# A change to a kernel

A Trainium2 kernel in raw Bass. Each change is traced through the code before it is run; then its result is given, and at the end why.

## The inputs

From the reference program:

~~~python
kernel_name = 'mk_seq_postln_d2_jaxref_r8_93d863'
~~~

The reference program's inputs, by name, type and shape:

~~~text
L0_attn_x: float32 [16, 512, 128]
L0_attn_Wq: float32 [128, 128]
L0_attn_Wk: float32 [128, 128]
L0_attn_Wv: float32 [256, 128]
L0_attn_Wg: float32 [256, 128]
L0_attn_Wo: float32 [128, 256]
L0_attn_g_norm_w: float32 [64]
L0_ffn_router_kernel_DE: float32 [128, 8]
L0_ffn_kernel_gating_EDF: float32 [8, 128, 256]
L0_ffn_kernel_up_EDF: float32 [8, 128, 256]
L0_ffn_kernel_down_EFD: float32 [8, 256, 128]
L1_attn_Wq: float32 [8, 16, 16]
L1_attn_Wk: float32 [8, 16, 16]
L1_attn_Wv: float32 [8, 16, 16]
L1_attn_W1: float32 [128, 128]
L1_attn_W2: float32 [128, 128]
L1_attn_gn_w: float32 [128]
L1_attn_gn_b: float32 [128]
L1_ffn_Wg: float32 [128, 8]
L1_ffn_W1: float32 [8, 128, 512]
L1_ffn_W3: float32 [8, 128, 512]
L1_ffn_W2: float32 [8, 512, 128]
~~~

## The kernel

This version passes the check below. Parts that the changes do not touch are left out, as marked.

~~~python
import concourse.bass as bass
from concourse import mybir
from contextlib import ExitStack
P = 128
SEQS, T, D = 16, 512, 128
CH = T // P
TILES = SEQS * CH
TOKENS = SEQS * T
E, TOPK = 8, 2
ROWS = 256
STEPS = TOKENS * TOPK // ROWS + E - 1
EARLY = 11
# ... lines 13 to 19 left out
WIDE = D + 2
# ... lines 21 to 45 left out
def wait_count(eng, sem, n):
    if isinstance(n, int) and n <= 0:
        return
    eng.wait_ge(sem, n)
# ... lines 50 to 73 left out
def build(nc, x, x_T, w_proj, wo, gnorm, rope, router0, gate0, up0, down0,
# ... lines 75 to 82 left out
    with whole:
        def keep(name, shape, dt=F32):
            return whole.enter_context(nc.sbuf_tensor(name, shape, dt))
        c_ident = keep("c_ident", [P, P])
# ... lines 87 to 230 left out
        class Router:
            def __init__(self, name, sb, sem, w_router, keep_logits):
# ... lines 233 to 252 left out
                self.xT_there = sem(name + "_xT_there")
# ... lines 254 to 269 left out
            def transposes(self, pe, bank, xb, t):
                for c in range(CH):
                    last = nc.tensor.transpose(bank[:, c * P:(c + 1) * P], xb[:, c, :], c_ident[:])
                last.then_inc(self.tp, 1)
            def logits_mm(self, pe, bank, t):
                pe.wait_ge(self.xT_there, t.n + 1)
# ... lines 276 to 379 left out
        class SplitTables:
            def __init__(self, sb, over, sem, first, second, groups=2):
# ... lines 382 to 395 left out
                self.ex, self.exc, self.before, self.rowf = (row(n, STEPS) for n in ("ex", "exc", "before", "rowf"))
# ... lines 397 to 419 left out
            def first(self, dve):
# ... lines 421 to 436 left out
                L(nc.vector.tensor_reduce(self.before[:, k], past_n, AX.X, ALU.add))
                L(nc.vector.tensor_tensor(rowf, c_steps[:, k], self.before[:, k], ALU.subtract))
# ... lines 439 to 470 left out
            def second_rows(self, dve):
# ... lines 472 to 477 left out
                L(nc.vector.tensor_reduce(self.before[:, k], past_n, AX.X, ALU.add))
                nc.vector.scalar_tensor_tensor(exc, over_e, -float(E), ex, ALU.mult, ALU.add)
                L(nc.vector.scalar_tensor_tensor(rowf, c_steps[:, 0:n], float(ROWS), self.before[:, k], ALU.mult, ALU.add))
# ... lines 481 to 483 left out
        def first_layer():
            ph = ExitStack()
            with ph:
# ... lines 487 to 535 left out
                xg = [over(f"e_xg{i}", [P, ROWS // P, WIDE], "sT", skip=1056 * i) for i in range(4)]
# ... lines 537 to 559 left out
                q_ev, k_ev, v_ev, g_ev = sem("q_ev"), sem("k_ev"), sem("v_ev"), sem("g_ev")
                qr_there, kT_there = sem("qr_there"), sem("kT_there")
                kt_mm, kt_ev = sem("kt_mm"), sem("kt_ev")
                sc_mm, sT_there = sem("sc_mm"), sem("sT_there")
# ... lines 564 to 567 left out
                y_mm, r_there, x1_there, x1_kept = sem("y_mm"), sem("r_there"), sem("x1_there"), sem("x1_kept")
# ... lines 569 to 573 left out
                e_ld = [sem(f"e_ld{i}") for i in range(4)]
                e_st = st_sems[0]
                e_x_mm, e_x_hi_there, e_x_ev = sem("e_x_mm"), sem("e_x_hi_there"), sem("e_x_ev")
# ... lines 577 to 594 left out
                def tp_bank(n):
                    return bank(n, psum[4], psum[0])
# ... lines 597 to 602 left out
                def before(n):
                    return n if n < ALONE else n - 1
# ... lines 605 to 611 left out
                def _(sp):
# ... lines 613 to 616 left out
                    def body(ts):
# ... lines 618 to 620 left out
                        if isinstance(ts[0].n, int) and ts[0].n == 0:
                            sp.dma_start(w_raw[:], w_proj).then_inc(s_wp, 16)
                            sp.dma_start(c_ident[:], ident).then_inc(s_id, 16)
# ... lines 624 to 635 left out
                    def load_tile(n):
# ... lines 637 to 646 left out
                        wait_count(sp, e_x_ev, n - 3)
                        row = sp.value_load(t_row[0:1, n:n + 1], min_val=0, max_val=E * REGION + (SPARE - E - 1) * ROWS)
                        sp.dma_start(xg[n % 4][:], scattered[bass.ds(row, ROWS), :].rearrange("(p r) d -> p r d", p=P)
                                     ).then_inc(e_ld[n % 4], 16)
# ... lines 651 to 656 left out
                        load_tile(n)
                        if n == ALONE + 16:
                            sp.wait_ge(g_mm, SEQS)
                            for to, source in zip(early, early_from):
                                sp.dma_start(to[:], source).then_inc(s_early, 16)
                        if n == EARLY_STEPS + 13:
                            for i in range(4):
                                sp.wait_ge(e_st[i], SENT * ((EARLY_STEPS + 3 - i) // 4))
                            for t in first_two:
                                comb.load(sp, t)
                @block.gpsimd
                def _(pool):
                    nc.gpsimd.memset(c_half[:], -0.5).then_inc(s_cset, 1)
                    nc.gpsimd.memset(c_ones[:], 1.0).then_inc(s_cset, 1)
                    nc.gpsimd.memset(c_zero[:], 0).then_inc(s_cset, 1)
                    nc.gpsimd.memset(w_r[:, E:], 0.0).then_inc(s_pad, 1)
                    router.clear_weights(pool)
                    pool.wait_ge(s_cset, 3)
                    pool.wait_ge(s_const, n_const)
                    def body(ts):
                        z, _, b, c, d, e, f = ts
                        if f and not (isinstance(f.n, int) and f.n >= SEQS - 5):
                            if b:
                                router.scatter_pair(pool, f, 2, sc_mm, b.n + 1)
                            else:
                                router.scatter_pair(pool, f, 2)
                            router.scatter_pair(pool, f, 3)
                        if d and b:
                            norm.power(pool, d)
                        if c and not (isinstance(c.n, int) and c.n >= BY_ROOT):
                            pool.wait_ge(ch_ss.sem, 2 * c.n + 2)
                            wait_count(pool, ogn_there, c.n)
                            nc.gpsimd.tensor_tensor(inv_rms[:], mse[:], c_half[:, 0:CH * H0], ALU.pow).then_inc(inv_there, 1)
                        if d and not b:
                            norm.power(pool, d)
                        if e:
                            router.scatter_pair(pool, e, 0)
                            if z:
                                router.scatter_pair(pool, e, 1, router.tp, d.n + 1)
                            else:
                                for q in range(1, 4):
                                    router.scatter_pair(pool, e, q)
                        if d:
                            router.put_places(pool, d)
                    run_steps(pool, first, last, SEQS, lags + [5, 6], body)
                    for n in range(STEPS):
                        pool.wait_ge(e_idx_there, n + 1)
                        pool.wait_ge(e_y_there, n + 1)
                        for i in range(ROWS // P):
                            nc.gpsimd.indirect_dma_start(
                                out=expert_out, out_offset=bass.IndirectOffsetOnAxis(ap=idx[n % 4][:, i:i + 1], axis=0),
                                in_=ysb[n % 4][:, i, :], in_offset=None).then_inc(e_st[n % 4], 16)
                        if n == EARLY_STEPS + 8:
                            comb.norm.set_up(pool)
                        if n == EARLY_STEPS + 13:
                            comb.norm.power(pool, first_two[0])
                        if n == EARLY_STEPS + 15:
                            pool.wait_ge(comb.norm.inv, 1)
                            comb.norm.power(pool, first_two[1])
                    for i in range(2):
                        pool.wait_ge(router.sent[i], SCATTERS * SEQS // 2)
                    for i in range(4):
                        pool.wait_ge(e_st[i], SENT * ((STEPS + 3 - i) // 4))
                @block.scalar
                def _(act):
                    def turned_logits(d):
                        act.wait_ge(lgT_mm, d.n + 1)
# ... lines 724 to 730 stand in the diff
                                act.wait_ge(q_ev, SEQS)
                                act.wait_ge(k_ev, SEQS)
                                act.wait_ge(g_mm, SEQS)
                            if b == SURE:
                                act.wait_ge(tables.there, 4)
                            wait_count(act, e_u_mm, b - 3)
                            e = act.value_load(t_ex[0:1, b:b + 1], min_val=0, max_val=E - 1)
                            nc.scalar.copy(e_w_hi[b % RING][:], w_gu[:, bass.ds(e, 1), :, 0:F0].rearrange(
                                "p o g f -> p (o g) f")).then_inc(e_w_hi_there, 1)
                            act.wait_ge(e_x_mm, b + 1)
                            nc.scalar.copy(e_x_hi[b % RING][:], tp_bank(b)[:, 0:ROWS]).then_inc(e_x_hi_there, 1)
                        if 0 <= c < STEPS:
                            if c == 0:
                                act.wait_ge(og_there, 2 * SEQS)
                            act.wait_ge(e_g_mm, c + 1)
                            wait_count(act, e_h_there, c - 1)
                            nc.scalar.activation(sgl[c % 2][:], gate_bank(c)[:].rearrange("p (k n) -> p k n", k=2),
                                                 ACT.Silu).then_inc(e_sg_there, 1)
                        if 0 <= d < STEPS:
                            act.wait_ge(e_y_mm, d + 1)
                            wait_count(act, e_st[d % 4], SENT * (d // 4))
                            act.wait_ge(e_at_there, d + 1)
                            nc.scalar.copy(idx[d % 4][:], at[:, d:d + 1, :].rearrange("p o r -> p (o r)")).then_inc(e_idx_there, 1)
                            nc.scalar.copy(ysb[d % 4][:], y_bank(d)[:, 0:ROWS].rearrange("p (r d) -> p r d", d=D)
                                           ).then_inc(e_y_there, 1)
                    def exp_piece():
                        act.wait_ge(s_lx, 1)
                        nc.scalar.activation(ex_l[:], ex_l[:], ACT.Exp)
                        nc.scalar.activation(p2[:], p2[:], ACT.Exp).then_inc(s_ex, 1)
                        nc.scalar.preload_act_table_set("silu_and_others")
                    def tanh_piece():
                        act.wait_ge(s_dif, 1)
                        nc.scalar.activation(thn[:], dif[:], ACT.Tanh, scale=0.5).then_inc(s_th, 1)
                    def sum_weights(pair):
                        act.wait_ge(s_wx0, 16 * 3 * E)
                        for k in range(2):
                            for f in range(FC):
                                last_f = nc.scalar.activation(c_out[:, k, f, :], w_dn[:, 2 * pair + k, f, :], ACT.Copy,
                                                              scale=-1.0 / D, accum_out=mean_w[:, 2 * pair + k, f:f + 1])
                        last_f.then_inc(e_summed, 1)
                    def centre_weights(pair):
                        act.wait_ge(e_summed, pair + 1)
                        for k in range(2):
                            for f in range(FC):
                                w = w_dn[:, 2 * pair + k, f, :]
                                last_f = nc.scalar.activation(w, w, ACT.Identity, bias=mean_w[:, 2 * pair + k, f:f + 1])
                        last_f.then_inc(e_centered, 1)
                    def body(s):
                        z, a, b, c, d = turns(s)
                        if not b:
                            for u in UNITS.get(s, ()):
                                unit(u)
                        if b:
                            act.wait_ge(kt_mm, b.n + 1)
                            nc.scalar.copy(kt[:], T1[:, 0:(CH - 1) * P].rearrange("p (c k) -> p c k", c=CH - 1)
                                           ).then_inc(kt_ev, 1)
                        if z:
                            act.wait_ge(s_x[z.odd], z.half * 16 + 16)
                            wait_count(act, g_mm, z.n - 1)
                            nc.scalar.copy(x_hi[z.odd][:], xT[z.odd][:]).then_inc(x_hi_there, 1)
                        if c and not b:
                            act.wait_ge(ogT_mm, c.n + 1)
                            nc.scalar.copy(ogT[:], TT).then_inc(ogT_ev, 1)
                        if d:
                            wait_count(act, router.sent[d.odd], SCATTERS * d.half)
                            wait_count(act, x1_kept, d.n - 1)
                            norm.apply(act, r, x1[d.odd][:, :, 0:D], d, x1_there)
                        if a:
                            act.wait_ge(v_mm, a.n + 1)
                            nc.scalar.copy(v[a.odd][:], B01.rearrange("p b (c n) -> p (b c) n", c=2)).then_inc(v_ev, 1)
# ... lines 801 to 805 left out
                        if d:
                            act.wait_ge(router.tp, d.n + 1)
                            nc.scalar.copy(router.xT[:], T0).then_inc(router.xT_there, 1)
# ... lines 809 to 813 left out
                        if a:
                            act.wait_ge(g_mm, a.n + 1)
                            wait_count(act, og_there, 2 * (a.n - 1))
                            nc.scalar.activation(sg[a.odd][:], B23.rearrange("p b (c n) -> p (b c) n", c=2),
                                                 ACT.Silu).then_inc(g_ev, 1)
# ... lines 819 to 826 left out
                                                 ACT.Square).then_inc(sq_there, 1)
                        if 0 <= s - CENTRING - 1 < E // 2:
                            centre_weights(s - CENTRING - 1)
                        if 0 <= s - CENTRING < E // 2:
                            sum_weights(s - CENTRING)
                    nc.scalar.preload_act_table_set("silu_and_others")
                    act.wait_ge(s_wp, 16)
                    nc.scalar.copy(w_hi[:], w_raw[:]).then_inc(w_hi_there, 1)
                    for s in range(SEQS + 5):
                        body(s)
                    for u in range(ALONE, STEPS + DRAIN):
                        unit(u)
                        if u == ALONE + 20:
                            exp_piece()
                        if u == ALONE + 24:
                            tanh_piece()
                        if u == EARLY_STEPS + 17:
                            comb.norm.squares(act, comb.r[0], first_two[0], comb.used)
                        if u == EARLY_STEPS + 19:
                            comb.norm.squares(act, comb.r[1], first_two[1], comb.used)
                        if u == EARLY_STEPS + 20:
                            comb.norm.apply(act, comb.r[0], xb[0], first_two[0], x2_there)
                        if u == FOLD:
                            act.wait_ge(s_early, 16 * len(early))
                            act.wait_ge(wv_mm, 1)
                            nc.scalar.copy(w_v[:], V_BANK[:, 0:P]).then_inc(wv_there, 1)
                            act.wait_ge(w2_mm, 1)
                            nc.scalar.copy(w_2[:], W_BANK[:, 0:P]).then_inc(w2_there, 1)
                            nc.scalar.activation(w_2g[:], W_BANK[:, 0:P], ACT.Copy, scale=g_w[:, 0:1]).then_inc(w2_there, 1)
                            comb.norm.apply(act, comb.r[1], xb[1], first_two[1], x2_there)
                        if u == FOLD + 1:
                            act.wait_ge(gb_mm, 1)
                            nc.scalar.copy(gb_hi[:], G_BANK[0:1, 0:D]).then_inc(gb_hi_there, 1)
                @block.vector
                def _(dve):
                    dve.wait_ge(w_hi_there, 1)
                    nc.vector.tensor_tensor(w_lo[:], w_raw[:], w_hi[:].bitcast(F32), ALU.subtract).then_inc(w_split, 1)
                    def set_up():
                        dve.wait_ge(s_w, n_w)
                        dve.wait_ge(s_const, n_const)
                        nc.vector.tensor_copy(base[:], c_region[:])
                        nc.vector.tensor_copy(c_tri[:], tri_f[:])
                        nc.vector.tensor_scalar(w_on[:], w_o[:], g_n[:, 0:1], None, ALU.mult).then_inc(s_wo, 1)
                        dve.wait_ge(s_wo, 1)
                    def masked_scores(b):
                        dve.wait_ge(sc_mm, b.n + 1)
                        for j, two in enumerate((B01, B23)):
                            nc.vector.tensor_tensor(
                                sT[:, 2 * j:2 * j + 2, :, :].rearrange("p h c t -> p (h c) t"),
                                two.rearrange("p h (c t) -> p (h c) t", c=CH),
                                c_causal[:].unsqueeze(1).to_broadcast([P, 2 * CH, P]), ALU.mult).then_inc(sT_there, 1)
                    def state(b, c):
                        dve.wait_ge(U_mm, (CH - 1) * b.n + c + 1)
                        nc.vector.tensor_tensor(S[c % 2][:].rearrange("p (h n) -> p h n", h=H0),
                                                U[:, 0:DV0].unsqueeze(1).to_broadcast([P, H0, DV0]),
                                                m_blk[:].rearrange("p (h n) -> p h n", h=H0), ALU.mult).then_inc(S_there, 1)
                    def sum_of_squares(c):
                        ch_ss.start(dve, c)
                        ch_ss.link(nc.vector.tensor_reduce(ssq[:], osq[:].rearrange("p c (h n) -> p (c h) n", h=H0),
                                                       AX.X, ALU.add))
                        wait_count(dve, inv_there, min(c.n, BY_ROOT))
                        ch_ss.link(nc.vector.tensor_scalar(mse[:], ssq[:], 1.0 / DV0, LN_EPS, ALU.mult, ALU.add))
                        ch_ss.end()
                    def gated(t, j):
                        dve.wait_ge(sq_there, 2 * t.n + j + 1)
                        dve.wait_ge(g_ev, t.n + 1)
# ... lines 893 to 899 stand in the diff
                                dve.wait_ge(g_mm, SEQS)
                                dve.wait_ge(x_hi_there, SEQS)
                                dve.wait_ge(o_mm, 2 * SEQS)
                            if b == SURE:
                                dve.wait_ge(tables.there, 4)
                            e = dve.value_load(t_ex[0:1, b:b + 1], min_val=0, max_val=E - 1)
                            dve.wait_ge(e_ld[b % 4], b // 4 * 16 + 16)
                            nc.vector.tensor_copy(at[:, b:b + 1, :].rearrange("p o r -> p (o r)"), xg[b % 4][:, :, D:D + 1].rearrange("p r o -> p (r o)")
                                                  ).then_inc(e_at_there, 1)
                            dve.wait_ge(e_w_hi_there, b + 1)
                            nc.vector.tensor_tensor(
                                e_w_lo[b % RING][:], w_gu[:, bass.ds(e, 1), :, 0:F0].rearrange("p o g f -> p (o g) f"),
                                e_w_hi[b % RING][:].bitcast(F32), ALU.subtract).then_inc(e_w_there, 1)
                            dve.wait_ge(e_x_hi_there, b + 1)
                            nc.vector.tensor_tensor(e_x_lo[b % RING][:], tp_bank(b)[:, 0:ROWS], e_x_hi[b % RING][:].bitcast(F32),
                                                    ALU.subtract).then_inc(e_x_ev, 1)
                        if 0 <= c < STEPS:
                            dve.wait_ge(e_u_mm, c + 1)
                            dve.wait_ge(e_sg_there, c + 1)
                            nc.vector.tensor_tensor(h[c % RING][:], up_bank(c)[:].rearrange("p (k n) -> p k n", k=2),
                                                    sgl[c % 2][:], ALU.mult).then_inc(e_h_there, 1)
                    l1, l2 = top_l[:, :, 0:CH], top_l[:, :, CH:]
                    def difference_piece():
                        nc.vector.tensor_tensor(p2[:], l2, l1, ALU.subtract)
                        def by_seq(a):
                            return a[:].rearrange("p (b c) e -> p b c e", b=SEQS)
                        nc.vector.tensor_tensor(by_seq(ex_l), by_seq(logits), l1.unsqueeze(3).to_broadcast(
                            [P, SEQS, CH, E]), ALU.subtract).then_inc(s_lx, 1)
                    def probabilities_piece():
                        L = ch_r.link
                        ch_r.start(dve, Turn(0, 0, 0))
                        dve.wait_ge(s_ex, 1)
                        nc.vector.tensor_scalar(dif[:], p2[:], -1.0, 1.0, ALU.mult, ALU.add)
                        L(nc.vector.tensor_reduce(zsum[:], ex_l[:], AX.X, ALU.add))
                        L(nc.vector.reciprocal(zsum[:], zsum[:]))
                        nc.vector.tensor_tensor(dif[:], dif[:], zsum[:].rearrange("p (b c) -> p b c", b=SEQS),
                                                ALU.mult).then_inc(s_dif, 1)
                    def weights_piece():
                        dve.wait_ge(s_th, 1)
                        nc.vector.tensor_scalar(w_top[:, :, 0:CH], thn[:], 0.5, 0.5, ALU.mult, ALU.add)
                        nc.vector.tensor_scalar(w_top[:, :, CH:], thn[:], -0.5, 0.5, ALU.mult, ALU.add)
                        nc.vector.tensor_copy(base[:], c_region[:])
                    def body(s):
                        z, a, b, c, d, e = turns(s, lags + [5])
                        if s == 20:
                            for u in UNITS[s]:
                                unit(u)
                        if s == EARLY + 5:
                            tables.snapshot(dve)
                        if c:
                            gated(c, 1)
                            if not b:
                                sum_of_squares(c)
                        if b:
                            masked_scores(b)
                        if d:
                            dve.wait_ge(y_mm, d.n + 1)
                            wait_count(dve, x1_there, d.n)
                            if isinstance(d.n, int) and d.n < 2:
                                dve.wait_ge(s_xr, (16, 64)[d.n])
                            nc.vector.tensor_tensor(r[:], T0.rearrange("p (c d) -> p c d", c=CH),
                                                    xres[:, bass.ds(d.n * CH, CH), :], ALU.add).then_inc(r_there, 1)
                        if e:
                            router.rows_of(dve, RK, e)
                        if a:
                            dve.wait_ge(q_mm, a.n + 1)
                            nc.vector.tensor_tensor(qm[:], B01, t_q, ALU.mult).then_inc(q_ev, 1)
                        if d:
                            dve.wait_ge(r_there, d.n + 1)
# ... lines 969 to 1012 left out
                    for u in range(ALONE, STEPS + DRAIN):
# ... lines 1014 to 1030 left out
                                comb.weights(dve, t)
                        if u == EARLY_STEPS + 16:
                            comb.sum(dve, first_two[0])
                        if u == EARLY_STEPS + 18:
                            comb.sum(dve, first_two[1])
                        if u == FOLD:
                            nc.vector.tensor_scalar(ones_r[:], c_ident[0:1, :], 0.0, 1.0, ALU.mult, ALU.add).then_inc(set_there, 1)
                        if u == FOLD + 1:
                            dve.wait_ge(gb_hi_there, 1)
                            nc.vector.tensor_tensor(gb_lo[:], G_BANK[0:1, 0:D], gb_hi[:].bitcast(F32), ALU.subtract
                                                    ).then_inc(set_there, 1)
                @block.tensor
                def _(pe):
                    pe.wait_ge(s_id, 16)
                    def thirds(t, w_at):
                        hi, lo = x_hi[t.odd], x_lo[t.odd]
                        return ((hi, w_hi[:, w_at]), (lo, w_hi[:, w_at]), (hi, w_lo[:, w_at]))
                    def project_all(bank, t, i):
                        for k, (x_, w_) in enumerate(thirds(t, slice(i * P, (i + 1) * P))):
                            mm = nc.tensor.matmul(bank, w_, x_[:], start=(k == 0), stop=(k == 2))
                        return mm
                    def project_tokens(banks, t, i):
                        n = H0 * DV0
                        for j in range(CH):
                            for k, (x_, w_) in enumerate(thirds(t, slice(4 * P + i * n, 4 * P + i * n + n))):
                                mm = nc.tensor.matmul(banks[j // 2][:, (j % 2) * n:(j % 2) * n + n],
                                                      x_[:, j * P:(j + 1) * P], w_, start=(k == 0), stop=(k == 2))
                        return mm
                    def scores(b):
                        for c in range(CH):
                            for h in range(H0):
                                rows = slice(DK0 * h, DK0 * (h + 1))
                                mm = nc.tensor.matmul(B[h][:, c * P:(c + 1) * P], kT[b.odd][rows, c * P:(c + 1) * P],
                                                      qr[b.odd][rows, c * P:(c + 1) * P], start=True, stop=True)
                        mm.then_inc(sc_mm, 1)
                    def state(b, c):
                        wait_count(pe, S_there, (CH - 1) * b.n + c)
                        for h in range(H0):
                            rows = slice(DK0 * h, DK0 * (h + 1))
                            mm = nc.tensor.matmul(U[rows, 0:DV0], kt[:, c, rows], v[b.odd][:, c, h * DV0:(h + 1) * DV0],
                                                  start=(c == 0), stop=(c == CH - 2), skip_group_check=True)
                        mm.then_inc(U_mm, 1)
                    def outputs(b, c):
                        at = (c % 2) * H0 * DV0
                        if c % 2 == 0:
                            wait_count(pe, og_there, 2 * b.n + c // 2)
                        if c:
                            pe.wait_ge(S_there, (CH - 1) * b.n + c)
                            nc.tensor.matmul(O[:, at:at + H0 * DV0], qr[b.odd][:, c * P:(c + 1) * P], S[(c - 1) % 2][:],
                                             start=(c % 2 == 0), stop=False, skip_group_check=True)
                        for h in range(H0):
                            mm = nc.tensor.matmul(O[:, at + h * DV0:at + (h + 1) * DV0], sT[:, h, c, :],
                                                  v[b.odd][:, c, h * DV0:(h + 1) * DV0],
                                                  start=(c == 0 and h == 0), stop=(h == H0 - 1), skip_group_check=True)
                        if c % 2:
                            mm.then_inc(o_mm, 1)
                    def gated_transposes(c, d):
                        if isinstance(c.n, int) and c.n == 0:
                            pe.wait_ge(s_w, n_w)
                            pe.wait_ge(s_const, n_const)
                            pe.wait_ge(s_wo, 1)
                        pe.wait_ge(ogn_there, c.n + 1)
                        if d:
                            pe.wait_ge(router.xT_there, d.n + 1)
                        for j in range(2):
                            for i in range(CH):
                                mm = nc.tensor.transpose((T0, T1)[j][:, i * P:(i + 1) * P],
# ... lines 1098 to 1117 stand in the diff
                                pe.wait_ge(lgT_there, SEQS)
                                pe.wait_ge(ogT_ev, SEQS)
                            pe.wait_ge(e_w_there, c + 1)
                            pe.wait_ge(e_x_ev, c + 1)
                            wait_count(pe, e_h_there, before(c))
                            for g, bank_of, done in ((0, gate_bank, e_g_mm), (1, up_bank, e_u_mm)):
                                for i in range(2):
                                    f = i * P
                                    for k, (w_, x_) in enumerate(((e_w_hi, e_x_hi), (e_w_hi, e_x_lo), (e_w_lo, e_x_hi))):
                                        mm = nc.tensor.matmul(bank_of(c)[:, i * ROWS:(i + 1) * ROWS],
                                                              w_[c % RING][:, g, f:f + P], x_[c % RING][:],
                                                              start=(k == 0), stop=(k == 2))
                                mm.then_inc(done, 1)
                        if 0 <= d < STEPS:
                            if d == 0:
                                pe.wait_ge(e_centered, E // 2)
                                pe.wait_ge(tables.there, 2)
                            if d == ALONE:
                                pe.wait_ge(og_there, 2 * SEQS)
                                pe.wait_ge(sq_there, 2 * SEQS)
                            if d == SURE:
                                pe.wait_ge(tables.there, 4)
                            e = pe.value_load(t_ex[0:1, d:d + 1], min_val=0, max_val=E - 1)
                            pe.wait_ge(e_h_there, d + 1)
                            wait_count(pe, e_y_there, before(d))
                            for i in range(ROWS // P):
                                for f in range(FC):
                                    mm = nc.tensor.matmul(y_bank(d)[:, i * D:(i + 1) * D],
                                                          h[d % RING][:, f, i * P:(i + 1) * P],
# ... lines 1147 to 1152 stand in the diff
                            for u in UNITS[s]:
                                unit(u)
                        if b:
                            pe.wait_ge(kT_there, b.n + 1)
                            pe.wait_ge(v_ev, b.n + 1)
                            pe.wait_ge(g_ev, b.n + 1)
                            scores(b)
                        if e:
                            router.ranks_mm_(pe, RK, e)
                        if d:
                            pe.wait_ge(ogT_ev, d.n + 1)
                            if e and not b:
                                pe.wait_ge(router.xT_there, e.n + 1)
                            for i in range(CH):
                                for j in range(2):
                                    mm = nc.tensor.matmul(T0[:, i * D:(i + 1) * D], ogT[:, j, i * P:(i + 1) * P],
                                                          w_on[:, j, :], start=(j == 0), stop=(j == 1))
                            mm.then_inc(y_mm, 1)
                        if b:
                            wait_count(pe, ogT_ev, b.n - 1)
                            for j in range(CH - 1):
                                mm = nc.tensor.transpose(T1[:, j * P:(j + 1) * P], kT[b.odd][:, j * P:(j + 1) * P],
                                                         c_ident[:])
                            mm.then_inc(kt_mm, 1)
                            pe.wait_ge(sT_there, 2 * b.n + 1)
                        if a:
                            if isinstance(a.n, int) and a.n == 0:
                                pe.wait_ge(w_split, 1)
                            pe.wait_ge(x_there, a.n + 1)
                            project_all(B[0], a, 0)
                            project_all(B[1], a, 1).then_inc(q_mm, 1)
                        if b:
                            pe.wait_ge(sT_there, 2 * b.n + 2)
                            outputs(b, 0)
                        if a:
                            project_all(B[2], a, 2)
                            project_all(B[3], a, 3).then_inc(k_mm, 1)
                        if b:
                            pe.wait_ge(kt_ev, b.n + 1)
                            if e:
                                pe.wait_ge(router.idx_there, e.n + 1)
                            state(b, 0)
                        if a:
                            pe.wait_ge(q_ev, a.n + 1)
                            project_tokens(B[0:2], a, 0).then_inc(v_mm, 1)
                        if b:
                            state(b, 1)
                            outputs(b, 1)
                        if d and not b:
                            for u in UNITS.get(s, ()):
                                unit(u)
                        if c and not b:
                            pe.wait_ge(r_there, d.n + 1)
                            gated_transposes(c, None)
                            pe.wait_ge(ogT_ev, c.n + 1)
                        if d:
                            pe.wait_ge(x1_there, d.n + 1)
                            pe.wait_ge(r_there, d.n + 1)
                            router.transposes(pe, T0, x1[d.odd][:, :, 0:D], d)
                        if b:
                            state(b, 2)
                        if a:
                            pe.wait_ge(k_ev, a.n + 1)
                            project_tokens(B[2:4], a, 1).then_inc(g_mm, 1)
                        if d:
                            pe.wait_ge(router.xT_there, d.n + 1)
                            if isinstance(d.n, int) and d.n == 0:
# ... lines 1220 to 1226 left out
                        if d:
# ... lines 1228 to 1231 left out
                            nc.tensor.transpose(LGT, lgT[:], c_ident[:]).then_inc(router.lg_mm, 1)
# ... lines 1233 to 1238 left out
                    for u in range(ALONE, STEPS + DRAIN):
                        unit(u)
                        if u == FOLD:
# ... lines 1242 to 1244 left out
                            pe.wait_ge(e_x_ev, STEPS)
# ... lines 1246 to 1300 left out
        def second_layer():
            ph = ExitStack()
            with ph:
# ... lines 1304 to 1344 left out
                xg = [sb(f"e_xg{i}", [P, ROWS // P, WIDE]) for i in range(4)]
# ... lines 1346 to 1360 left out
                v_mm, v_ev, kt_mm, kt_ev = sem("v_mm"), sem("v_ev"), sem("kt_mm"), sem("kt_ev")
                qx_there = sem("qx_there")
                sc_mm, sT_there = sem("sc_mm"), sem("sT_there")
# ... lines 1364 to 1368 left out
                y_mm, r_there, x3_there, x3_kept = sem("y_mm"), sem("r_there"), sem("x3_there"), sem("x3_kept")
                SENT = 16 * (ROWS // P)
                e_ld = [sem(f"e_ld{i}") for i in range(4)]
                e_st = st_sems[1]
                e_x_mm, e_x_hi_there, e_x_ev = sem("e_x_mm"), sem("e_x_hi_there"), sem("e_x_ev")
# ... lines 1374 to 1394 left out
                def tp_bank(n):
                    return psum[0] if n >= ALONE and (n - ALONE) % 2 == 0 else psum[4]
# ... lines 1397 to 1408 left out
                def _(sp):
                    def load_tile(n):
# ... lines 1411 to 1419 left out
                        wait_count(sp, e_x_ev, n - 3)
                        row = sp.value_load(t_row[0:1, n:n + 1], min_val=0, max_val=E * REGION + (SPARE - E - 1) * ROWS)
                        sp.dma_start(xg[n % 4][:], scattered[bass.ds(row, ROWS), :].rearrange("(p r) d -> p r d", p=P)
                                     ).then_inc(e_ld[n % 4], 16)
# ... lines 1424 to 1451 left out
                def _(pool):
# ... lines 1453 to 1466 left out
                    def paced(y, a, b, c1, c2, d, e):
                        if e:
# ... lines 1469 to 1473 left out
                            if b:
                                router.scatter_pair(pool, e, 2, sT_there, 4 * b.n + 4)
# ... lines 1476 to 1525 left out
                def _(act):
                    def unit(u):
                        b, c, d = u, u - 2, u - 5
                        if b < STEPS:
# ... lines 1530 to 1542 left out
                            act.wait_ge(e_x_mm, b + 1)
                            nc.scalar.copy(x_hi[b % RING][:], tp_bank(b)[:, 0:ROWS]).then_inc(e_x_hi_there, 1)
# ... lines 1545 to 1575 left out
                    def step(s, fill):
                        _, y, a, b, c1, c2, d = turns(s)
                        if c2 and not b:
                            norm.squares(act, r, c2, r_there)
                            fill(1)
                        if d:
                            act.wait_ge(router.tp, d.n + 1)
                            nc.scalar.copy(router.xT[:], T0[:, :]).then_inc(router.xT_there, 1)
# ... lines 1584 to 1612 left out
                        if c2 and b:
                            norm.squares(act, r, c2, r_there)
                        if a:
# ... lines 1616 to 1624 left out
                            nc.scalar.copy(vz[a.odd][:].rearrange("p c g k d -> p (c g) k d")[:, :, 0:3:2, :],
                                           B[2][:].rearrange("p (n k d) -> p n k d", k=2, d=DH1)).then_inc(v_ev, 1)
# ... lines 1627 to 1682 left out
                def _(dve):
                    def masked_scores(b, half):
                        dve.wait_ge(sc_mm, 2 * b.n + half + 1)
                        for g in range(2):
                            nc.vector.tensor_tensor(
                                sT[half][:, 2 * g:2 * g + 2, :, :].rearrange("p g n t -> p (g n) t"),
                                pairs[2 + g].rearrange("p g (n t) -> p (g n) t", n=4),
                                c_causal[:].unsqueeze(1).to_broadcast([P, 8, P]), ALU.mult).then_inc(sT_there, 1)
                    def residual(c2):
# ... lines 1692 to 1694 left out
                        nc.vector.tensor_tensor(r[:], T0[:].rearrange("p (c d) -> p c d", c=CH),
                                                xres[:, bass.ds(c2.n * CH, CH), :], ALU.add).then_inc(r_there, 1)
                    def unit(u):
                        b, c = u, u - 2
                        if b < STEPS:
# ... lines 1700 to 1709 left out
                            dve.wait_ge(e_ld[b % 4], b // 4 * 16 + 16)
                            nc.vector.tensor_copy(at[:, b:b + 1, :].rearrange("p o r -> p (o r)"), xg[b % 4][:, :, D:D + 1].rearrange("p r o -> p (r o)")
                                                  ).then_inc(e_at_there, 1)
                            nc.vector.tensor_copy(wt[:, b:b + 1, :].rearrange("p o r -> p (o r)"),
                                                  xg[b % 4][:, :, D + 1:WIDE].rearrange("p r o -> p (r o)")
# ... lines 1715 to 1720 left out
                            nc.vector.tensor_tensor(x_lo[b % RING][:], tp_bank(b)[:, 0:ROWS], x_hi[b % RING][:].bitcast(F32),
                                                    ALU.subtract).then_inc(e_x_ev, 1)
# ... lines 1723 to 1820 left out
                def _(pe):
# ... lines 1822 to 1866 left out
                    def unit(u):
                        b, c, d = u, u - 2, u - 4
                        if b < STEPS:
                            if b == 0:
                                pe.wait_ge(sT_there, 4 * SEQS)
                                pe.wait_ge(kt_ev, SEQS)
                            if b == ALONE:
                                pe.wait_ge(router.xT_there, SEQS)
                                pe.wait_ge(r_there, SEQS)
                            pe.wait_ge(e_ld[b % 4], b // 4 * 16 + 16)
                            wait_count(pe, e_x_ev, b if b < ALONE else b - 1)
                            for i in range(ROWS // P):
                                mm = nc.tensor.transpose(tp_bank(b)[:, i * P:(i + 1) * P], xg[b % 4][:, i, 0:D], c_ident[:])
                            mm.then_inc(e_x_mm, 1)
                        if 0 <= c < STEPS:
# ... lines 1882 to 1885 left out
                            pe.wait_ge(e_x_ev, c + 1)
# ... lines 1887 to 1917 left out
                    def step(s, fill):
                        _, _, a, b, c1, c2, d = turns(s)
                        if b:
# ... lines 1921 to 1925 left out
                            pe.wait_ge(v_ev, b.n + 1)
# ... lines 1927 to 1930 left out
                        if c2 and not (a or b):
                            wait_count(pe, router.xT_there, c2.n - 1)
                            wait_count(pe, r_there, c2.n)
                            project_out(c2)
                            fill(1)
                            pe.wait_ge(r_there, c2.n + 1)
                        if d:
                            pe.wait_ge(x3_there, d.n + 1)
                            wait_count(pe, r_there, d.n + 1)
# ... lines 1940 to 1949 left out
                        if a:
                            pe.wait_ge(x2_there, a.n + 1)
                            if d:
                                pe.wait_ge(router.xT_there, d.n + 1)
                            else:
                                wait_count(pe, r_there, a.n - 3)
                                wait_count(pe, xT_ev, a.n)
                            for j in range(CH):
                                mm = nc.tensor.transpose(T0[:, j * P:(j + 1) * P], xb[a.odd][:, j, :], c_ident[:])
                            mm.then_inc(xT_mm, 1)
                        if b:
                            pe.wait_ge(sT_there, 4 * b.n + 2)
                            scores(b, 1)
                        if d:
                            pe.wait_ge(router.xT_there, d.n + 1)
# ... lines 1965 to 1969 left out
                        if c2 and (a or b):
                            if a:
                                pe.wait_ge(xT_ev, a.n + 1)
                            elif d:
                                pe.wait_ge(router.xT_there, d.n + 1)
                            project_out(c2)
                        if b:
# ... lines 1977 to 1979 left out
                            pe.wait_ge(sT_there, 4 * b.n + 4)
# ... lines 1981 to 1990 left out
                        if c1:
# ... lines 1992 to 1996 left out
                            for i in range(CH):
                                mm = nc.tensor.transpose(T1[:, i * P:(i + 1) * P], yb[:, i * P:(i + 1) * P], c_ident[:])
# ... lines 1999 to 2007 left out
                        if a:
                            pe.wait_ge(kT_there, a.n + 1)
                            for j in range(CH - 1):
                                mm = nc.tensor.transpose(B[3][:, j * P:(j + 1) * P], kT[a.odd][:, j * P:(j + 1) * P],
                                                         c_ident[:])
# ... lines 2013 to 2128 left out
~~~

## The check

Each version is built for the chip and then run in the instruction-level simulator with its race detector on. The run must end, and the outputs must be finite and agree with the reference within bounds. A version can fail by a data race, a semaphore race, a deadlock, NaN or inf, wrong values, a read of memory that it has not written, or a refusal by the build. The simulator fills memory that was never written with NaN and refuses most reads of bytes that still belong to an earlier tile.

## Change 1, to the kernel above

~~~diff
--- before.py
+++ after.py
@@ -724,7 +724,7 @@
                         wait_count(act, router.lg_mm, d.n)
                         nc.scalar.copy(lgT[:], T1[:, 0:P]).then_inc(lgT_there, 1)
                     def unit(u):
-                        b, c, d = u, u - 2, u - 5
+                        b, c, d = u, u - 3, u - 6
                         if b < STEPS:
                             if b == 0:
                                 act.wait_ge(tables.there, 2)
@@ -893,7 +893,7 @@
                         nc.vector.tensor_tensor(og[t.odd][:, 2 * j:2 * j + 2, :], O.rearrange("p (c n) -> p c n", c=2),
                                                 sg[t.odd][:, 2 * j:2 * j + 2, :], ALU.mult).then_inc(og_there, 1)
                     def unit(u):
-                        b, c = u, u - 2
+                        b, c = u, u - 3
                         if b < STEPS:
                             if b == 0:
                                 dve.wait_ge(tables.there, 2)
@@ -1098,20 +1098,7 @@
                                                      og[c.odd][:, i, j * P:(j + 1) * P], c_ident[:])
                         mm.then_inc(ogT_mm, 1)
                     def unit(u):
-                        b, c, d = u, u - 2, u - 4
-                        if b < STEPS:
-                            if b == 0:
-                                pe.wait_ge(sT_there, 2 * SEQS)
-                                pe.wait_ge(g_ev, SEQS)
-                                pe.wait_ge(v_ev, SEQS)
-                            if b == ALONE:
-                                pe.wait_ge(router.xT_there, SEQS)
-                                pe.wait_ge(r_there, SEQS)
-                            pe.wait_ge(e_ld[b % 4], b // 4 * 16 + 16)
-                            wait_count(pe, e_x_ev, before(b))
-                            for i in range(ROWS // P):
-                                mm = nc.tensor.transpose(tp_bank(b)[:, i * P:(i + 1) * P], xg[b % 4][:, i, 0:D], c_ident[:])
-                            mm.then_inc(e_x_mm, 1)
+                        b, c, d = u, u - 3, u - 5
                         if 0 <= c < STEPS:
                             if c == ALONE:
                                 pe.wait_ge(router.idx_there, SEQS)
@@ -1147,6 +1134,19 @@
                                                           w_dn[:, bass.ds(e, 1), f, :].rearrange("p o d -> p (o d)"),
                                                           start=(f == 0), stop=(f == FC - 1))
                             mm.then_inc(e_y_mm, 1)
+                        if b < STEPS:
+                            if b == 0:
+                                pe.wait_ge(sT_there, 2 * SEQS)
+                                pe.wait_ge(g_ev, SEQS)
+                                pe.wait_ge(v_ev, SEQS)
+                            if b == ALONE:
+                                pe.wait_ge(router.xT_there, SEQS)
+                                pe.wait_ge(r_there, SEQS)
+                            pe.wait_ge(e_ld[b % 4], b // 4 * 16 + 16)
+                            wait_count(pe, e_x_ev, before(b))
+                            for i in range(ROWS // P):
+                                mm = nc.tensor.transpose(tp_bank(b)[:, i * P:(i + 1) * P], xg[b % 4][:, i, 0:D], c_ident[:])
+                            mm.then_inc(e_x_mm, 1)
                     def body(s):
                         _, a, b, c, d, e = turns(s, lags + [5])
                         if s == 20:
~~~

### Trace

1. Hunks in order.
   - ACT `unit`: c goes from u-2 to u-3 and d from u-5 to u-6. This touches `sgl`, `idx`, `ysb`, `y_bank`, and semaphores `e_sg_there`, `e_idx_there`, `e_y_there`.
   - DVE `unit`: c goes from u-2 to u-3. This touches `h`, `up_bank`, `e_h_there`.
   - PE `unit`, first part: c becomes u-3 and d becomes u-5. The transpose block b leaves the head of the unit.
   - PE `unit`, last part: the same block, text unchanged, now stands after the d block. It touches `tp_bank`, `xg`, `e_ld`, `e_x_ev`, `e_x_mm`.

2. Rings under the longer lag: can tile b overwrite operands that tile b-3 still needs? ACT holds `e_w_hi[b % RING]` behind `wait_count(act, e_u_mm, b - 3)`, so gate/up tiles 0..b-4 are done. At b=7 that covers tiles 0..3. RING's value is left out, but the guard itself did not move, and it fits a ring of four. The `e_x_hi` copy follows it on ACT. DVE's `e_w_lo` and `e_x_lo` follow through `e_w_hi_there` and `e_x_hi_there`. The guard still orders the reuse for a ring of four.

3. `h[c % RING]`: DVE writes tile c after `dve.wait_ge(e_u_mm, c + 1)`. On PE, c and d remain two apart, and down tiles up to c-3 are issued before gate tile c. The Trainium skill states that matmuls start and complete in program order, so the increment for c covers those readers; a ring of four overwrites c-4. `sgl[c % 2]` keeps `wait_count(act, e_h_there, c - 1)`. Both close.

4. Gate progress: does PE's c part wait for anything behind PE's own b part? In unit 6, c=3 needs `e_w_there` 4, `e_x_ev` 4 and, with c below ALONE, `e_h_there` 3. DVE produces h tile 2 in its unit 5, after b=5. ACT also reaches c=2 in unit 5. Those need transpose 5, issued in PE unit 5. No cycle here.

5. ACT's weight guard in unit 6 asks for `e_u_mm` 3, tiles 0..2; PE issues gate tile 2 in unit 5. This also closes.

6. Down block and the moved transposes: can PE's wait on `e_y_there` be met before PE issues transpose b? The lines are `wait_count(pe, e_y_there, before(d))` on PE, now ahead of `mm.then_inc(e_x_mm, 1)`, and on ACT `act.wait_ge(e_x_mm, b + 1)` ahead of the d part that increments `e_y_there`. `before` returns n while n < ALONE.
   - Unit 5: PE d=0, `before(0)` = 0, no wait. Down tile 0 is issued after `e_h_there` 1, then transpose 5 brings `e_x_mm` to 6. ACT unit 5 passes b=5, and its d is -1, so nothing evacuates y tile 0. `e_y_there` stays 0.
   - Unit 6: PE d=1, `before(1)` = 1 if ALONE > 1, so PE waits for `e_y_there` >= 1. Transpose 6 stands after that wait. ACT in unit 6 has b=6 and waits for `e_x_mm` >= 7, while the count is 6. ACT's d=0 copy, `then_inc(e_y_there, 1)`, stands after that wait.
   PE waits for ACT, and ACT waits for PE. No other printed instruction of this layer increments either semaphore.

7. Is this cycle already in the passing code? There, transpose b precedes the down block. PE unit u with d=u-4 below ALONE waits for `e_y_there` u-4, hence tile u-5, which ACT copies in its unit u. But transpose u has already been issued, so ACT's `e_x_mm` wait is met. The move, not only the lag, removes that.

8. Does ALONE exceed 1? Its value is left out. For d >= ALONE, `before(d)` = d-1 asks only for tile u-7, copied in ACT unit u-1, and the cycle vanishes. The printed structure points to several units before ALONE: UNITS is taken at s == 20 by a separate branch and at other steps by `UNITS.get(s, ())`, while the later loop begins at `range(ALONE, ...)`. With two or more early units, d=1 meets the strict form.

9. Tail: the last loop ends at STEPS + DRAIN - 1. With STEPS = 8192*2/256 + 7 = 71, ACT's d=70 now needs u=76, so DRAIN must be at least 6; the former d=u-5 needed 5. DRAIN's value is left out and the diff does not raise it. If it is 5, ACT never copies tile 70 and Pool waits forever at `pool.wait_ge(e_y_there, n + 1)` for n=70. This too would be a hang, later than step 6.

10. Weighing: the ring and bank reuse guards examined hold, so no race appears ahead of the stop. The first fault is the PE/ACT cycle at unit 6, and it is independent of timing when ALONE is at least 2. A short DRAIN would add a second hang. The forecast is that the simulator stops with PE waiting on `e_y_there` and ACT on `e_x_mm`.

Verdict before the run: it deadlocks (chance of passing: 5 in 100).

### Result

The version deadlocked.

~~~text
DeadlockException: Deadlock detected!
simulate(): machine quiescent with 7 timeline(s) still parked — deadlock:
  Core 0: ACT waits for PE, PE waits for ACT.
  The program has branches, so an instruction said to be still to come may never run.
  Core 0: ACT is stuck at I-3062 (TensorCopy, kernel.py:741): a_e_x_mm (Sem196) is 6 and must be >= 7. PE I-10574 (Matmult, kernel.py:1148) would add 1, but comes 8 instructions after I-31695, where PE is stuck; 64 more instructions would add to it.
  Core 0: PE is stuck at I-31695 (FusedRegOps, just before kernel.py:1132): a_e_y_there (Sem206) is 0 and must be >= 1. ACT I-3069 (TensorCopy, kernel.py:754) would add 1, but comes 5 instructions after I-3062, where ACT is stuck; 70 more instructions would add to it.
  Core 0: SP is stuck at I-337 (TensorLoad, kernel.py:648): a_e_x_ev (Sem198) is 6 and must be >= 7. DVE I-6433 (TensorTensor, kernel.py:914) would add 1, but DVE is stuck at it; 64 more instructions would add to it.
  Core 0: DVE is stuck at I-6433 (TensorTensor, kernel.py:914): a_e_x_hi_there (Sem197) is 6 and must be >= 7. ACT I-3062 (TensorCopy, kernel.py:741) would add 1, but ACT is stuck at it; 64 more instructions would add to it.
  Core 0: PL is stuck at I-1775 (EventSemaphore, just before kernel.py:706): a_e_idx_there (Sem208) is 0 and must be >= 1. ACT I-3068 (TensorCopy, kernel.py:753) would add 1, but comes 4 instructions after I-3062, where ACT is stuck; 70 more instructions would add to it.
~~~

## Trying a fix

Step 6 found this cycle: ACT's line 741 holds `a_e_x_mm` at 6 of 7, PE before line 1132 holds `a_e_y_there` at 0 of 1. ACT must copy tile 0 in unit 5; `u - 5` supplies that without the longer tail that `u - 6` on PE would need.

~~~diff
--- before.py
+++ after.py
@@ -725,5 +725,5 @@
                         nc.scalar.copy(lgT[:], T1[:, 0:P]).then_inc(lgT_there, 1)
                     def unit(u):
-                        b, c, d = u, u - 3, u - 6
+                        b, c, d = u, u - 3, u - 5
                         if b < STEPS:
                             if b == 0:
~~~

PE unit u now waits for y tile u-6, which ACT copies in unit u-1, where the transposes it needs are already issued. ACT's tile 70 falls in unit 75 as before the change, so `DRAIN` still suffices. The gate and up work keeps its longer lag and the transposes stay last. The remaining risk is the left-out code around `FOLD`, where gate and down tiles now run one unit later and may share banks. Chance of passing: 77 in 100.

The patched version passed the check.

The run confirms that the cycle is cured in the simulator; the patched version was not run on a chip. "PE unit u now waits for y tile u-6" holds while d = u-5 is below `ALONE`; from there it is u-7. "ACT must copy tile 0 in unit 5" is too strict: by the printed lines, `u - 6` on PE with ACT left at `u - 6` breaks this cycle too (not run). It also fits the tail: 71 increments show ACT's unit 76. The patch gives up ACT's later y copy. The `FOLD` worry guessed at left-out lines.

## Why change 1 failed

The rule, from the code and message: each engine takes its waits in program order. Before the change, transpose b was issued ahead of the down block, so ACT's wait was met before PE asked for y. A chip would hang too (not run): the Trainium skill names unsatisfiable semaphore waits as a cause of hangs and ScalarE's queue as strict FIFO.

The trace in hindsight. The forecast was right, and step 6 decided it. Step 7's "not only the lag" credits the lag wrongly: both d parts moved by one unit, which leaves their relation as it was, so the move alone closes the cycle. One detail of step 9 is false: with a short DRAIN, Pool would stop first at `pool.wait_ge(e_idx_there, n + 1)`, which stands before the `e_y_there` wait and is also fed by ACT's d part. Step 8 rested on ALONE, which is left out; PE waiting for 1 while transpose 6 is unissued means `before(1)` = 1, so ALONE is at least 2. Step 9's DRAIN doubt is settled by the message: one named ACT instruction and "70 more" give 71 increments of `e_y_there`, one per step, so tile 70 is emitted and no second hang lies there. The patched version, with u-5, needs one unit fewer still. Step 2 assumed a RING of four, which is not printed; the patched version's pass leaves no checked fault there.

To carry over. When a block that feeds another engine is moved behind a wait, or a stage's lag changes, list what each engine must receive before it issues what the other awaits, with the actual semaphore counts, for a unit of each form that the waits take: here unit 5 has no wait for y and unit 6 has one.
